# A change to a kernel

A Trainium2 kernel in raw Bass. Each change is traced through the code before it is run; then its result is given, and at the end why.

## The inputs

From the reference program:

~~~python
kernel_name = 'mk_recurrent_d2_jaxref_r8_0c68e0'
~~~

The reference program's inputs, by name, type and shape:

~~~text
L0_attn_x: float32 [16, 256, 128]
L0_attn_W: float32 [512, 128]
L0_attn_b: float32 [512]
L0_attn_ln_w: float32 [128]
L0_attn_ln_b: float32 [128]
L0_ffn_W_in: float32 [21840, 128]
L0_ffn_b_in: float32 [21840]
L0_ffn_W_out: float32 [128, 21840]
L1_attn_Wq: float32 [128, 128]
L1_attn_Wk: float32 [128, 128]
L1_attn_Wv: float32 [128, 128]
L1_attn_conv_q: float32 [128, 4]
L1_attn_conv_k: float32 [128, 4]
L1_attn_conv_v: float32 [128, 4]
L1_attn_Wb: float32 [16, 128]
L1_attn_Wa: float32 [16, 128]
L1_attn_A_log: float32 [16]
L1_attn_dt_bias: float32 [16]
L1_attn_Wg: float32 [128, 128]
L1_attn_norm_w: float32 [8]
L1_attn_Wo: float32 [128, 128]
L1_ffn_wqkv: float32 [2, 128, 1536]
L1_ffn_q_scale: float32 [2, 64]
L1_ffn_k_scale: float32 [2, 64]
L1_ffn_wo: float32 [2, 512, 128]
L1_ffn_ln_g: float32 [2, 128]
L1_ffn_ln_b: float32 [2, 128]
L1_ffn_w1: float32 [2, 128, 682]
L1_ffn_b1: float32 [2, 682]
L1_ffn_w2: float32 [2, 341, 128]
L1_ffn_b2: float32 [2, 128]
~~~

## The kernel

This version passes the check below. Parts that the changes do not touch are left out, as marked.

~~~python
from contextlib import ExitStack
import numpy as np
import concourse.bass as bass
from concourse import mybir
F32 = mybir.dt.float32
BF16 = mybir.dt.bfloat16
U32 = mybir.dt.uint32
I32 = mybir.dt.int32
ALU = mybir.AluOpType
ACT = mybir.ActivationFunctionType
AX = mybir.AxisListType
P = 128
B, T, D = 16, 256, 128
# ... lines 14 to 19 left out
TREES, FAN, DEPTH = 4, 4, 5
# ... lines 21 to 23 left out
PICK = TREES * FAN
ROW = 2 * FAN * D + FAN
NH, HD = 16, 8
# ... lines 27 to 29 left out
CT, CB = 64, 16
U0, A0, W0, K0, OPW = 0, 32, 48, 80, 112
LAYERS, HEADS, DH, WIN = 2, 8, 64, 64
INNER = HEADS * DH
HID = 341
HCH = [(0, 128), (128, 128), (256, 85)]
HB = 4
# ... lines 37 to 39 left out
EARLY0 = ("ident", "cols", "pen")
# ... lines 41 to 64 left out
        self.sem, self.per = ctx.semaphore(name), per
    def after(self, u, k=None):
        return u * self.per + (self.per if k is None else k)
class Chain:
    def __init__(self, ctx, nc, eng, name, per):
        self.sem, self.per, self.eng, self.n = ctx.semaphore(name), per, eng, 0
# ... lines 71 to 79 left out
    def link(self, ins):
        self.wait(self.mark(ins))
# ... lines 82 to 103 left out
def load_phase(nc, m, inp):
    with Phase(nc) as ctx:
# ... lines 106 to 110 left out
        def _(sp):
            for dst, src in pairs[:half]:
                sp.dma_start(dst, src).then_inc(loaded, 16)
            sp.wait_ge(loaded, 16 * len(pairs))
        @block.scalar
        def _(act):
            for dst, src in pairs[half:]:
                act.dma_start(dst, src).then_inc(loaded, 16)
            act.wait_ge(loaded, 16 * len(pairs))
RSQRT_OPS = 12
def rsqrt(dve, ch, out, v, add, half, bits, a, floor=None):
    if floor is None:
        ch.link(dve.tensor_scalar(half, v, add, 0.5, ALU.add, ALU.mult))
# ... lines 124 to 126 left out
    ch.link(dve.tensor_scalar(out.bitcast(I32), bits, -1.0, float(0x5F3759DF - 2 ** 31 - 2 ** 22), ALU.mult, ALU.add))
# ... lines 128 to 131 left out
def layer0_phase(nc, m, a):
    with Phase(nc) as ctx:
        sb = lambda n, s, d=F32: ctx.enter_context(nc.sbuf_tensor(n, s, d))
        ps = lambda n, s, d=F32: ctx.enter_context(nc.psum_tensor(n, s, d))
        st = lambda n, per=1: Step(ctx, nc, n, per)
        w = {k: sb(k, s) for k, s in SHAPES0.items() if k not in m and k != "pen"}
        xT = sb("l0_xT", [P, 3, GW])
        AT = sb("l0_AT", [P, 5, GW])
# ... lines 140 to 163 left out
        S = ps("l0_S", [P, GT, 256])
# ... lines 165 to 223 left out
        def _(pool):
# ... lines 225 to 231 left out
            def gather(L, r):
                if L == 4:
                    pool.wait_ge(idx4_ready.sem, idx4_ready.after(r // GT))
                    at = idx[4][:, r // GT % 2, r % GT * TREES:(r % GT + 1) * TREES]
                else:
                    pool.wait_ge(idx5_ready.sem, idx5_ready.after(r))
                    at = idx[5][:, r % 2, :]
                if r >= SLOTS:
                    pool.wait_ge(spread[L].sem, spread[L].after(r - SLOTS))
                for p in range(TREES):
                    pool.indirect_dma_start(rows[L][:, r % SLOTS, p, :], None, a[f"table{L}"],
                                            bass.IndirectOffsetOnAxis(ap=at[:, p:p + 1], axis=0)).then_inc(got[L][r % SLOTS].sem, 16)
            def sigmoids(h):
                pool.wait_ge(gate_kept.sem, gate_kept.after(h, 3))
                for z in (gi, gf):
                    pool.tensor_scalar(z[:], z[:], 0.5, 0.5, ALU.mult, ALU.add).then_inc(fi_ready.sem, 1)
            def scale(h):
                pool.wait_ge(n_ready.sem, n_ready.after(h))
                ch.link(pool.tensor_tensor(n_[:], n_[:], wide("lnw0"), ALU.mult))
                pool.tensor_tensor(n_[:], n_[:], wide("lnb0"), ALU.add).then_inc(affine.sem, 1)
# ... lines 252 to 261 left out
        def _(pe):
# ... lines 263 to 269 left out
            def turn_x(h):
                pe.wait_ge(xn_ready.sem, xn_ready.after(h))
                tp_free("x", h)
                for j in range(GT):
                    ins = pe.transpose(tp[:, j * P:(j + 1) * P], m["xn_tok"][:, h * GT + j, :], m["ident"][:])
                ins.then_inc(x_turned.sem, 1)
            def turn_c(h):
                pe.wait_ge(c_ready.sem, c_ready.after(h))
                tp_free("c", h)
                for j in range(GT):
                    ins = pe.transpose(tp[:, j * P:(j + 1) * P], c[:, j * P:(j + 1) * P], m["ident"][:])
                ins.then_inc(c_turned.sem, 1)
            def turn_m(h):
                pe.wait_ge(xn1_ready.sem, xn1_ready.after(h))
                tp_free("m", h)
                for j in range(GT):
                    ins = pe.transpose(tp[:, j * P:(j + 1) * P], m["xn_tok"][:, h * GT + j, :], m["ident"][:])
                ins.then_inc(m_turned.sem, 1)
            def gate(h, n):
# ... lines 289 to 294 left out
                else:
                    for j in range(GT):
                        at = slice(j * P, (j + 1) * P)
                        pe.matmul(gate_ps[:, at], m["ones"][0:1, :], w["bo0"][0:1, :], start=True, stop=False)
                        ins = pe.matmul(gate_ps[:, at], xT[:, h % 3, at], wq, start=False, stop=True)
# ... lines 300 to 310 left out
            def penalty(h, k):
# ... lines 312 to 315 left out
                for j in range(GT):
# ... lines 317 to 320 left out
                    for at in range(0, width_of(k), nodes):
                        ins = pe.matmul(log_ps[n % 2][at:at + nodes, j * P:(j + 1) * P], off, pen16[:], start=False, stop=True, skip_group_check=True)
                ins.then_inc(log_full.sem, 1)
            def weigh(h, k):
# ... lines 325 to 327 left out
                at = lambda q, j: AT[0:width_of(q), slot_of(q), j * P:(j + 1) * P]
                mm = lambda out, q, j, c0, c1, start: pe.matmul(out, at(q, j), w["top_out"][0:width_of(q), q, c0:c1], start=start, stop=True, skip_group_check=True)
# ... lines 330 to 349 left out
            def spread_rows(L, r):
                h, j = r // GT, r % GT
                out = acc[h % 2][:, j, :]
                if L == 4:
# ... lines 354 to 356 left out
                    pe.matmul(out, m["ident"][:], ftop[:, h % 2, j, :], start=(j == 0), stop=False, skip_group_check=True)
                for k in range(PICK):
# ... lines 359 to 361 left out
                    ins = pe.matmul(out, m["ident"][:], rows[L][:, r % SLOTS, p, (FAN + f) * D:(FAN + f + 1) * D],
# ... lines 363 to 399 left out
        def _(act):
# ... lines 401 to 403 left out
            def keep_xT(h):
# ... lines 405 to 407 left out
                act.copy(xT[:, h % 3, :], tp[:]).then_inc(xT_ready.sem, 1)
            def keep_m(h):
                act.wait_ge(m_turned.sem, m_turned.after(h))
                act.copy(m["xT_pad"][:, h * SG:(h + 1) * SG, TAPS - 1:], tp[:].rearrange("p (s t) -> p s t", t=T)).then_inc(m_kept.sem, 1)
            def keep_ftop(h):
# ... lines 413 to 416 left out
                act.copy(ftop[:, h % 2, :, :], S[:, :, PICK:PICK + D]).then_inc(ftop_kept.sem, 1)
# ... lines 418 to 488 left out
        def _(dve):
            ch = Chain(ctx, nc, dve, "l0_dve", 0)
            four = lambda ap: ap.rearrange("p (a f) -> p a f", f=FAN)
            def dots(L, r):
# ... lines 493 to 497 left out
                ch.link(dve.tensor_reduce(four(dot[L][:]), prod, AX.X, ALU.add))
                if r >= 2:
                    dve.wait_ge(act_ready[L].sem, act_ready[L].after(r - 2))
                dve.tensor_tensor(four(pick[L][:, r % 2, :]), four(dot[L][:]), rows[L][:, s, :, 2 * FAN * D:], ALU.add).then_inc(pick_ready[L].sem, 1)
            def moves(at, tiles, best, hits, ranked, move, read=None):
# ... lines 503 to 505 left out
                ch.link(dve.tensor_reduce(best, at, AX.X, ALU.max))
                spread_out = best.rearrange("p (j t) -> p j t", t=TREES).unsqueeze(3).broadcast_to(shape)
                ins = dve.tensor_tensor(split(hits), at, spread_out, ALU.is_equal)
# ... lines 509 to 516 left out
            def choose(h, d):
                if d == 0:
                    dve.wait_ge(weighed.sem, POS[h, 0] + 1)
                    at = tp[:, 0:GT * PICK].rearrange("p (j t f) -> p j t f", t=TREES, f=FAN)
                else:
                    dve.wait_ge(weighed.sem, POS[h, (0, 1, 3, 11)[d]] + 1)
                    c0 = (0, 160, 0, PICK + D)[d]
                    at = S[:, :, c0:c0 + PICK].rearrange("p j (t f) -> p j t f", f=FAN)
                moves(at, GT, mx[:], t1[:], t2[:], mw[:], (chosen[d], h))
# ... lines 526 to 530 left out
                if d < TOP - 1:
# ... lines 532 to 534 left out
                    dve.scalar_tensor_tensor(mask[d + 1][:], out.unsqueeze(2).broadcast_to(shape), float(OFF[d + 1]),
                                             nodes.unsqueeze(1).broadcast_to(shape), ALU.add, ALU.not_equal).then_inc(mask_ready[d + 1].sem, 1)
                else:
                    dve.tensor_tensor(idx[4][:, h % 2, :], out, w["base4"][:], ALU.add).then_inc(idx4_ready.sem, 1)
            def choose5(r):
                dve.wait_ge(act_ready[4].sem, act_ready[4].after(r))
                moves(actv[4][:, r % 2, :].rearrange("p (j t f) -> p j t f", j=1, f=FAN), 1, mx[:, 0:TREES], t1[:, 0:PICK], t2[:, 0:PICK], mw[:, 0:TREES])
                at = rel4[:, r // GT % 2, r % GT * TREES:(r % GT + 1) * TREES]
                ch.link(dve.scalar_tensor_tensor(rel5[:], at, float(FAN), mw[:, 0:TREES], ALU.mult, ALU.subtract))
                dve.tensor_tensor(idx[5][:, r % 2, :], rel5[:], w["base5"][:], ALU.add).then_inc(idx5_ready.sem, 1)
            def scan(h):
# ... lines 546 to 550 left out
                for s in range(SG):
                    at = slice(s * T, (s + 1) * T)
                    ins = dve.tensor_tensor_scan(c[:, at], gf[:, at], gz[:, at], 0.0, ALU.mult, ALU.add)
                ins.then_inc(c_ready.sem, 1)
            def norms(hx, hc, hm):
                if hm is not None:
                    x = m["x_tok"][:, hm * GT:(hm + 1) * GT, :]
                    dve.wait_ge(th_ready.sem, th_ready.after(hm))
                    ch.link(dve.scalar_tensor_tensor(ids(th[:]), go[:, hm % 3, :], 1.0, ids(th[:]), ALU.add, ALU.mult))
                    dve.wait_ge(t_ready.sem, t_ready.after(hm))
                    dve.scalar_tensor_tensor(t_[:], t_[:], 1.0, acc[hm % 2][:], ALU.add, ALU.mult).then_inc(acc_read.sem, 1)
                    dve.wait_ge(acc_read.sem, acc_read.after(hm))
                    ch.link(dve.tensor_tensor(t_[:], th[:], t_[:], ALU.mult))
                    dve.scalar_tensor_tensor(x, t_[:], 0.25, x, ALU.mult, ALU.add).then_inc(merged.sem, 1)
# ... lines 565 to 586 left out
                v = slice(cols[0], cols[-1] + 1)
# ... lines 588 to 622 left out
def prepare_phase(nc, m, scr, a):
    with Phase(nc) as ctx:
        sb = lambda n, s, d=F32: ctx.enter_context(nc.sbuf_tensor("pr_" + n, s, d))
        ps = lambda n: ctx.enter_context(nc.psum_tensor("pr_" + n, [P, GW], F32))
        st = lambda n, per=1: Step(ctx, nc, "pr_" + n, per)
# ... lines 628 to 654 left out
        field = lambda at, c, g: ops[:, c % 2, :, at:at + 32].rearrange("p n (i g d) -> p n i g d", g=2, d=HD)[:, :, :, g, :]
# ... lines 656 to 663 left out
        def _(sp):
# ... lines 665 to 668 left out
            for x, dst in (("a", za), ("b", zb)):
                for g in (0, 1):
                    sp.dma_start(dst[:, g, :], scr[x][8 * g:8 * g + 8].rearrange("b h t -> (b h) t")).then_inc(z_in.sem, 16)
# ... lines 672 to 724 left out
        def _(act):
            for h in range(NG):
                act.wait_ge(z_full.sem, z_full.after(h))
                act.copy(zst[:, h * SG:(h + 1) * SG, :], bank[6 + h % 2][0:2 * NH, :].rearrange("p (s t) -> p s t", t=T)).then_inc(z_kept.sem, 1)
# ... lines 729 to 770 left out
        def _(pool):
            ch = Chain(ctx, nc, pool, "pr_pool", 0)
            pool.wait_ge(gates_ready.sem, 1)
            for n, (c, g) in enumerate(groups):
# ... lines 775 to 792 left out
                pool.tensor_tensor(o[:, :, 1, :], o[:, :, 1, :], t, ALU.add).then_inc(pool_done.sem, 1)
                pool.wait_ge(pool_done.sem, pool_done.after(n))
        @block.vector
        def _(dve):
# ... lines 797 to 804 left out
            link(dve.tensor_scalar(u[:], e[:], 2.0, None, ALU.add))
# ... lines 806 to 809 left out
            for k in SOFT[-2:0:-1]:
                link(dve.scalar_tensor_tensor(p[:], p[:], k, w_[:], ALU.add, ALU.mult))
            link(dve.scalar_tensor_tensor(p[:], p[:], 1.0, zt[:], ALU.add, ALU.mult))
            link(dve.tensor_scalar(sp_[:], za[:], 0.0, None, ALU.max))
            dve.scalar_tensor_tensor(sp_[:], p[:], 2.0, sp_[:], ALU.mult, ALU.add).then_inc(sp_ready.sem, 1)
            dve.wait_ge(be_exp.sem, 1)
            link(dve.tensor_scalar(be[:], be[:], 1.0, None, ALU.add))
# ... lines 817 to 825 left out
            for n, (c, g) in enumerate(groups):
# ... lines 827 to 829 left out
                for k in (4, 2):
                    link(dve.tensor_tensor(sq[:, :, 0:k, :], sq[:, :, 0:k, :], sq[:, :, k:2 * k, :], ALU.add))
                dve.tensor_tensor(sq[:, :, 0, :], sq[:, :, 0, :], sq[:, :, 1, :], ALU.add).then_inc(ss_ready.sem, 1)
# ... lines 833 to 846 left out
                link(dve.tensor_reduce(L[:, b], th, AX.X, ALU.add))
# ... lines 848 to 851 left out
                link(dve.tensor_reduce(byt(mi[:, b]), tw, AX.X, ALU.add))
                link(dve.tensor_tensor(th, q[:, :, 1, :], K[:, :, 0, :], ALU.mult))
                link(dve.tensor_reduce(m21[:, b], th, AX.X, ALU.add))
# ... lines 855 to 864 left out
def local_weights_phase(nc, m):
    with Phase(nc) as ctx:
        ps = lambda n, s, d=F32: ctx.enter_context(nc.psum_tensor(n, s, d))
        st = lambda n, per=1: Step(ctx, nc, n, per)
# ... lines 869 to 872 left out
        def _(pe):
            for L in range(LAYERS):
                for side in (0, 1):
                    for k, (at, w) in enumerate(HCH):
                        c = COLS["lnb1"] + L
                        n = 6 * L + 3 * side + k
                        ins = pe.matmul(bias_ps[0:w, n:n + 1], m["w1"][:, L, side * HID + at:side * HID + at + w],
# ... lines 880 to 882 left out
        def _(pool):
            pool.tensor_copy(m["ident16"][:], m["ident"][:])
            pool.tensor_copy(m["mask16"][:], m["mask"][:])
        @block.vector
        def _(dve):
# ... lines 888 to 891 left out
            for w, ks in ((P, (0, 1)), (HCH[2][1], (2,))):
                pick = lambda ap: ap.rearrange("p (a k) -> p a k", k=3)[0:w, :, ks[0]:ks[-1] + 1]
                dve.tensor_tensor(pick(m["b1"][:]), pick(bias_ps[:, 0:6 * LAYERS]),
                                  pick(m["cols"][:, COLS["b1"]:COLS["b1"] + 6 * LAYERS]), ALU.add)
def local_phase(nc, m, scr):
    U = LAYERS * B
    with Phase(nc) as ctx:
        sb = lambda n, s, d=F32: ctx.enter_context(nc.sbuf_tensor("lo_" + n, s, d))
        ps = lambda n: ctx.enter_context(nc.psum_tensor("lo_" + n, [P, 512], F32))
        st = lambda n, per=1: Step(ctx, nc, "lo_" + n, per)
        NP = HEADS // 2
        hT = sb("hT", [P, 2, T])
        sq = sb("sq", [P, 2, 2 * INNER])
# ... lines 905 to 907 left out
        c1, c2 = sb("c1", [P, 2, 2 * INNER]), sb("c2", [P, 2, 2 * INNER])
        V, VE = sb("V", [P, 3, 2, INNER]), sb("VE", [P, 2, INNER])
        qT, kT = sb("qT", [P, 2, NP, T]), sb("kT", [P, 2, NP, T])
        prob, pT = sb("prob", [P, 2, 2, NP, P]), sb("pT", [P, 2, 2, NP, P])
        nmx, sums, rsum = sb("nmx", [P, 2, 2, NP]), sb("sums", [P, 2, 2 * NP]), sb("rsum", [P, 2, 2 * NP])
        oT = sb("oT", [P, 2, NP, T])
        y1 = sb("y1", [P, T + 1])
        sqx, lnv, rstd, hn = sb("sqx", [P, T]), sb("lnv", [P, T]), sb("rstd", [P, T]), sb("hn", [P, T])
        gg = sb("gg", [P, 3, T])
        yT, y2 = sb("yT", [P, B, T]), sb("y2", [P, T])
        NR = CB // 2
        ops, qo = sb("de_ops", [P, 2, NR, OPW]), sb("de_qo", [P, 2, 2, 2, NR, 2 * HD])
        S = sb("de_S", [P, NR, 2 * HD * HD])
        kS, outer = sb("de_kS", [P, 3, 2, HD, HD]), sb("de_outer", [P, 2, 2, HD, HD])
        part = sb("de_part", [P, 2 * HD * HD])
        pred, dv = sb("de_pred", [P, 32]), sb("de_dv", [P, 32])
        qS, o_, osq = sb("de_qS", [P, 2, HB * 2 * HD * HD]), sb("de_o", [P, 2, 2, HB, 2 * HD]), sb("de_osq", [P, 2, HB, 2 * HD])
        oss, olog, orms = sb("de_oss", [P, 4 * HB]), sb("de_olog", [P, 4 * HB]), sb("de_orms", [P, 4 * HB])
        turned = sb("de_turned", [P, 2, 2, HD, CB])
        q_ps, k_ps, v_ps, ft_ps, o_ps, h_ps = (ps(n) for n in ("q_ps", "k_ps", "v_ps", "ft_ps", "o_ps", "h_ps"))
        s_ps = ctx.enter_context(nc.psum_tensor("lo_s_ps", [P, 2, NP * P], F32))
        consts = st("consts")
# ... lines 930 to 936 stand in the diff
        var_full, rstd_ready, hn_ready = st("var_full"), st("rstd_ready"), st("hn_ready")
        g_full, gg_ready, u_ready, w2_full, y2_ready = st("g_full", 3), st("gg_ready", 3), st("u_ready", 3), st("w2_full"), st("y2_ready")
        t_full, t_kept = st("t_full"), st("t_kept")
        ops_in, qo_in, o_stored = ([st(f"de_{k}{z}", n) for z in (0, 1)] for k, n in (("ops_in", 16), ("qo_in", 16), ("o_stored", 32)))
        S_ready, qS_read, o_ready, oss_ready, orms_ready, o_normed = (st("de_" + k) for k in ("S_ready", "qS_read", "o_ready", "oss_ready", "orms_ready", "o_normed"))
        olog_ready, o_summed = st("de_olog_ready"), st("de_o_summed")
        turn_bank = lambda kind, k: o_ps if (kind, k) == ("qk", 2) or (kind, k) == ("prob", 3) else h_ps if (kind, k) == ("prob", 2) else ft_ps
        NH_ = NB // HB
        block = ctx.block()
        col = lambda k, i=0: m["cols"][:, COLS[k] + i:COLS[k] + i + 1]
        yin = lambda u: m["xT_pad"][:, u, TAPS - 1:] if u < B else yT[:, u - B, :]
        live = lambda *us: [0 <= u < U for u in us]
        @block.sync
        def _(sp):
            def load(c):
                if c >= 2:
                    sp.wait_ge(S_ready.sem, S_ready.after(NR * (c - 1) - 1))
                    sp.wait_ge(o_ready.sem, o_ready.after(2 * (c - 2) + 1))
                at = c * CB // CT
                r = (c * NR % (CT // 2)) * 2 * HD
                sp.dma_start(ops[:, c % 2].rearrange("p n x -> p (n x)"), scr["ops"][c]).then_inc(ops_in[c % 2].sem, 16)
                sp.dma_start(qo[:, c % 2].rearrange("p k i n x -> p (k i) (n x)"), scr["qo"][at].rearrange("p k i x -> p (k i) x")[:, :, r:r + NR * 2 * HD]).then_inc(qo_in[c % 2].sem, 16)
# ... lines 959 to 972 left out
            def store(c):
                sp.wait_ge(o_normed.sem, o_normed.after(2 * c + 1))
                for g in (0, 1):
                    dst = scr["o"][8 * g:8 * g + 8].rearrange("b (h v) t -> (b h) v t", v=HD)[:, :, c * CB:(c + 1) * CB]
                    sp.dma_start(dst, turned[:, c % 2, g]).then_inc(o_stored[c % 2].sem, 16)
# ... lines 978 to 987 left out
                    split_v(t - 1)
                if t >= 3 and t % 2 and (t - 3) // 2 < T // CB:
                    store((t - 3) // 2)
            for z in (0, 1):
                sp.wait_ge(o_stored[z].sem, o_stored[z].after(T // CB // 2 - 1))
        @block.tensor
        def _(pe):
            pe.wait_ge(consts.sem, 1)
            def project(u, i):
                if i == 0:
                    pe.wait_ge(hT_in[u % 2].sem, hT_in[u % 2].after(u // 2))
                n = 2 * u + i
                if n:
                    pe.wait_ge(parts.sem, n)
                at = slice(i * P, (i + 1) * P)
                for k, dst in ((0, q_ps), (1, k_ps)):
                    ins = pe.matmul(dst[:], hT[:, u % 2, at], m["wqkv"][:, u // B, k * INNER:(k + 1) * INNER], start=True, stop=True)
                ins.then_inc(qk_full.sem, 1)
                if n:
                    pe.wait_ge(v_kept.sem, n)
                if i == 0 and u >= 3:
# ... lines 1009 to 1016 stand in the diff
                        pe.wait_ge(pt_kept.sem, pt_kept.after(v - 1, 2))
# ... lines 1018 to 1032 stand in the diff
                    pe.matmul(s_ps[:, e, :], m["ident16"][:], flat(m["mask16"][:, j]), start=True, stop=False, skip_group_check=True)
                for k in range(NP):
                    for w in (0, 1):
                        for e in (0, 1):
                            r = slice(64 * e, 64 * e + 64)
                            q0 = (2 * j + w) * WIN
                            out = s_ps[64 * w:64 * w + 64, e, k * P:(k + 1) * P]
                            if w:
                                keys = kT[r, par, k, j * P:(j + 1) * P]
                            elif j:
                                keys = kT[r, par, k, WIN:3 * WIN].rearrange("p (w t) -> p w t", t=WIN)[:, ::-1, :]
                            else:
                                keys, out = kT[r, par, k, 0:WIN], out[:, 0:WIN]
                            ins = pe.matmul(out, qT[r, par, k, q0:q0 + WIN], keys, start=False, stop=True, skip_group_check=True)
                ins.then_inc(s_full.sem, 1)
            def turn_prob(v, j, e):
# ... lines 1049 to 1055 stand in the diff
                    pe.wait_ge(pt_kept.sem, pt_kept.after(v, 1))
                elif dst is h_ps:
                    if v:
# ... lines 1059 to 1065 stand in the diff
                    ins = pe.transpose(dst[:, k * P:(k + 1) * P], prob[:, j, e, k, :], m["ident"][:])
                ins.then_inc(pt_full.sem, 1)
            def weigh(v, j):
                par = v % 2
                pe.wait_ge(pt_kept.sem, pt_kept.after(v, 2 * j + 2))
                pe.wait_ge(v_kept.sem, v_kept.after(v))
                if j:
                    pe.wait_ge(VE_in[par].sem, VE_in[par].after(v // 2))
                if 2 * v + j:
                    pe.wait_ge(o_kept.sem, 2 * v + j)
                for k in range(NP):
                    for e in (0, 1):
                        hd = slice((2 * k + e) * DH, (2 * k + e + 1) * DH)
                        if j == 0:
                            ins = pe.matmul(o_ps[64 * e:64 * e + 64, k * P:(k + 1) * P], V[:, v % 3, 0, hd], pT[:, 0, e, k, :], start=True, stop=True)
                        else:
                            for w, src in ((0, VE[:, par, hd]), (1, V[:, v % 3, 1, hd])):
                                ins = pe.matmul(o_ps[64 * e:64 * e + 64, k * P + w * WIN:k * P + (w + 1) * WIN], src,
                                                pT[:, 1, e, k, w * WIN:(w + 1) * WIN], start=True, stop=True)
                ins.then_inc(pv_full.sem, 1)
            def out_proj(w):
                pe.wait_ge(o_kept.sem, o_kept.after(w))
# ... lines 1088 to 1100 left out
            def hidden(w, k):
                at, n = HCH[k]
                if k == 0:
                    pe.wait_ge(hn_ready.sem, hn_ready.after(w))
                elif k == 1:
                    last = min(w + 2, U - 1)
                    pe.wait_ge(v_kept.sem, v_kept.after(last))
                    if w:
                        pe.wait_ge(u_ready.sem, u_ready.after(w - 1, 2))
                else:
                    if w + 1 < U:
                        pe.wait_ge(pt_kept.sem, pt_kept.after(w + 1, 2))
                    else:
                        pe.wait_ge(t_kept.sem, t_kept.after(w - 1 - B))
                dst = (h_ps, v_ps, ft_ps)[k]
                for side in (0, 1):
                    ins = pe.matmul(dst[0:n, side * T:(side + 1) * T], m["w1"][:, w // B, side * HID + at:side * HID + at + n], hn[:], start=True, stop=True)
                ins.then_inc(g_full.sem, 1)
            def contract(x):
                pe.wait_ge(u_ready.sem, u_ready.after(x))
                for k, (at, n) in enumerate(HCH):
                    ins = pe.matmul(h_ps[:, 0:T], m["w2"][0:n, x // B, k, :], gg[0:n, k, :], start=(k == 0), stop=(k == 2))
                ins.then_inc(w2_full.sem, 1)
# ... lines 1124 to 1130 stand in the diff
            for t in range(U + 3):
                u, v, w, x = t, t - 1, t - 2, t - 3
                lu, lv, lw, lx = live(u, v, w, x)
                if lu:
                    project(u, 0)
                if lv:
                    turn_qk(v, 0, 0)
                if lx:
                    contract(x)
                if lv:
                    turn_qk(v, 0, 1)
                    turn_qk(v, 1, 0)
                    scores(v, 0)
                    turn_qk(v, 1, 1)
                if lw:
                    turn_prob(w, 1, 0)
                    turn_prob(w, 1, 1)
                if lx and x >= B:
                    turn_out(x)
                if lw:
                    weigh(w, 1)
                if lu:
# ... lines 1153 to 1156 left out
                if lv:
# ... lines 1158 to 1160 left out
                if lv:
# ... lines 1162 to 1166 left out
                if lv:
# ... lines 1168 to 1171 left out
        def _(act):
            ch = Chain(ctx, nc, act, "lo_act", 1)
            def squares(u, i):
                n = 2 * u + i
                act.wait_ge(qk_full.sem, n + 1)
                if n >= 2:
                    act.wait_ge(parts.sem, n - 1)
                act.activation(sq[:, i, 0:INNER], q_ps[:], ACT.Square)
                act.activation(sq[:, i, INNER:], k_ps[:], ACT.Square).then_inc(sq_ready.sem, 1)
            def keep_v(u, i):
# ... lines 1182 to 1186 left out
                act.copy(V[:, u % 3, i, :], v_ps[:]).then_inc(v_kept.sem, 1)
# ... lines 1188 to 1196 left out
                                             scale=rn[:, v % 2, j, 2 * k + e:2 * k + e + 1], bias=nmx[:, j, e, k:k + 1], accum_out=sums[:, j, e * NP + k:e * NP + k + 1])
                    ins.then_inc(prob_ready.sem, 1)
            def keep_pT(v, j, e):
                act.wait_ge(pt_full.sem, pt_full.after(v, 2 * j + e + 1))
                if v:
                    act.wait_ge(pv_full.sem, pv_full.after(v - 1, j + 1))
                act.copy(flat(pT[:, j, e, :, :]), turn_bank("prob", 2 * j + e)[:]).then_inc(pt_kept.sem, 1)
            def keep_o(v, j):
                act.wait_ge(pv_full.sem, pv_full.after(v, j + 1))
                if v >= 2:
                    act.wait_ge(wo_full.sem, wo_full.after(v - 2))
                act.copy(oT[:, v % 2, :, j * P:(j + 1) * P], o_ps[:].rearrange("p (k t) -> p k t", t=P)).then_inc(o_kept.sem, 1)
            def square_c(w):
                act.wait_ge(xc_full.sem, xc_full.after(w))
                if w:
                    act.wait_ge(var_full.sem, var_full.after(w - 1))
                act.activation(sqx[:], h_ps[:, 0:T], ACT.Square).then_inc(sqx_ready.sem, 1)
            def root(w):
                ch.begin(w)
                act.wait_ge(var_full.sem, var_full.after(w))
                ch.link(act.activation(lnv[:], h_ps[:, T:2 * T], ACT.Ln, bias=col("eps5")))
                if w:
# ... lines 1219 to 1224 stand in the diff
                act.wait_ge(ss_logged.sem, ss_logged.after(u))
                if u >= 2:
                    act.wait_ge(rot_ready.sem, rot_ready.after(u - 2))
                act.activation(rn[:, u % 2, :, :].rearrange("p a h -> p (a h)"), lns[:], ACT.Exp, scale=-0.5).then_inc(rn_ready.sem, 1)
            def gelu(w, k):
                at, n = HCH[k]
                act.wait_ge(g_full.sem, g_full.after(w, k + 1))
                if w:
                    act.wait_ge(w2_full.sem, w2_full.after(w - 1))
                src = (h_ps, v_ps, ft_ps)[k]
                c = 6 * (w // B) + 3 + k
                act.activation(gg[0:n, k, :], src[0:n, T:2 * T], ACT.Gelu, bias=m["b1"][0:n, c:c + 1]).then_inc(gg_ready.sem, 1)
            def o_roots(h):
                act.wait_ge(oss_ready.sem, oss_ready.after(h))
                if h:
                    act.wait_ge(o_normed.sem, o_normed.after(h - 1))
                act.activation(olog[:], oss[:], ACT.Ln, scale=1.0 / HD, bias=col("eps5")).then_inc(olog_ready.sem, 1)
                act.wait_ge(olog_ready.sem, olog_ready.after(h))
                act.activation(orms[:], olog[:], ACT.Exp, scale=-0.5).then_inc(orms_ready.sem, 1)
            def keep_out(x):
                act.wait_ge(t_full.sem, t_full.after(x - B))
                act.copy(sized(m["xn_tok"][:, (x - B) * 2:(x - B) * 2 + 2, :]), ft_ps[:, 0:T]).then_inc(t_kept.sem, 1)
            for t in range(U + 3):
                u, v, w, x = t, t - 1, t - 2, t - 3
                lu, lv, lw, lx = live(u, v, w, x)
                act.preload_act_table_set("natural_log_exp_and_others")
                if 0 <= t - 2 < NH_:
                    o_roots(t - 2)
                if lw:
                    exps(w, 1)
# ... lines 1255 to 1260 stand in the diff
                if lx and x >= B:
                    keep_out(x)
# ... lines 1263 to 1268 stand in the diff
                    keep_v(u, 1)
                if lw:
                    square_c(w)
                if lv:
                    keep_pT(v, 0, 0)
                if lw:
                    root(w)
                if lv:
                    keep_pT(v, 0, 1)
                if lu:
                    norm_roots(u)
                if lw:
                    gelu(w, 0)
                    gelu(w, 1)
                if lv:
                    keep_o(v, 0)
                if lw:
                    gelu(w, 2)
        @block.gpsimd
        def _(pool):
            ch = Chain(ctx, nc, pool, "lo_pool", 2)
            chd = Chain(ctx, nc, pool, "de_pool", 0)
# ... lines 1291 to 1297 left out
            by_key = lambda n, at, c: ops[:, n // NR % 2, n % NR, at:at + 16 * c].rearrange("p (i g k) -> p i g k", g=2, k=HD).unsqueeze(3).broadcast_to([P, c, 2, HD, HD])
            def recur(n):
                p, r = n // NR % 2, n % NR
                if r == 0:
                    pool.wait_ge(ops_in[p].sem, ops_in[p].after(n // NR // 2))
                now, new = S[:, n % NR], S[:, (n + 1) % NR]
                both = now.rearrange("p (g v k) -> p g v k", g=2, k=HD).unsqueeze(1).broadcast_to([P, 3, 2, HD, HD])
                link(pool.tensor_tensor(kS[:], both, by_key(n, U0, 3), ALU.mult))
                z = kS[:, 0:2].rearrange("p i g v k -> p (i g v) k")
                link(pool.tensor_tensor(z[:, :, 0:4], z[:, :, 0:4], z[:, :, 4:8], ALU.add))
                link(pool.tensor_tensor(z[:, :, 0:2], z[:, :, 0:2], z[:, :, 2:4], ALU.add))
                link(pool.tensor_tensor(pred[:], z[:, :, 0], z[:, :, 1], ALU.add))
                link(pool.tensor_tensor(dv[:], ops[:, p, r, W0:W0 + 32], pred[:], ALU.subtract))
                link(pool.tensor_tensor(outer[:], dv[:].rearrange("p (i g v) -> p i g v", g=2, v=HD).unsqueeze(4).broadcast_to([P, 2, 2, HD, HD]), by_key(n, K0, 2), ALU.mult))
                z = outer[:].rearrange("p i g v k -> p i (g v k)")
                link(pool.tensor_tensor(part[:], z[:, 0], z[:, 1], ALU.add))
                if n >= NR - 1:
                    pool.wait_ge(qS_read.sem, qS_read.after((n + 1 - NR) // HB))
                pool.tensor_tensor(new, part[:], kS[:, 2].rearrange("p g v k -> p (g v k)"), ALU.add).then_inc(S_ready.sem, 1)
                pool.wait_ge(S_ready.sem, S_ready.after(n))
            def rotate(u):
                ch.begin(u)
                recur(HB * u)
# ... lines 1321 to 1327 stand in the diff
                        pool.wait_ge(rn_ready.sem, rn_ready.after(u))
                    z = c1[:, i, INNER:].rearrange("p (h j) -> p h j", j=DH)
                    pool.tensor_tensor(z, z, rn[:, u % 2, i, HEADS:].unsqueeze(2).broadcast_to([P, HEADS, DH]), ALU.mult).then_inc(rot_ready.sem, 1)
                    pool.wait_ge(rot_ready.sem, rot_ready.after(u, i + 1))
            for u in range(U):
                rotate(u)
        @block.vector
        def _(dve):
            ss_summed = st("ss_summed")
            chp = Chain(ctx, nc, dve, "lo_dve_prob", 2)
            chd, chm = Chain(ctx, nc, dve, "de_dve", 0), Chain(ctx, nc, dve, "lo_dve_max", 0)
            def query(h):
                p, n0 = h // 2 % 2, HB * (h % 2)
                dve.wait_ge(qo_in[p].sem, qo_in[p].after(h // 4))
                dve.wait_ge(S_ready.sem, S_ready.after(HB * h + HB - 2))
                states = S[:, n0:n0 + HB].rearrange("p n (g v k) -> p (n g) v k", g=2, k=HD)
                for i in (0, 1):
                    q = qo[:, p, 0, i, n0:n0 + HB, :].rearrange("p n (g k) -> p (n g) k", k=HD).unsqueeze(2).broadcast_to([P, 2 * HB, HD, HD])
                    ins = dve.tensor_tensor(qS[:, i].rearrange("p (a v k) -> p a v k", v=HD, k=HD), states, q, ALU.mult)
                ins.then_inc(qS_read.sem, 1)
                dve.wait_ge(qS_read.sem, qS_read.after(h))
            def answer(h, part):
                p, n0 = h // 2 % 2, HB * (h % 2)
                o = o_[:, h % 2]
                if part == 0:
                    dve.tensor_reduce(o.rearrange("p i n x -> p (i n x)"), qS[:].rearrange("p i (a k) -> p (i a) k", k=HD), AX.X, ALU.add).then_inc(o_summed.sem, 1)
                    return
                dve.wait_ge(o_summed.sem, o_summed.after(h))
                dve.tensor_tensor(o, o, qo[:, p, 1, :, n0:n0 + HB, :], ALU.add).then_inc(o_ready.sem, 1)
                dve.wait_ge(o_ready.sem, o_ready.after(h))
                chd.link(dve.tensor_tensor(osq[:], o, o, ALU.mult))
                if h:
                    dve.wait_ge(orms_ready.sem, orms_ready.after(h - 1))
                dve.tensor_reduce(oss[:], osq[:].rearrange("p i n (g v) -> p (i n g) v", v=HD), AX.X, ALU.add).then_inc(oss_ready.sem, 1)
            def o_normalise(h):
                c = h // 2
                dve.wait_ge(orms_ready.sem, orms_ready.after(h))
                if c >= 2:
                    dve.wait_ge(o_stored[c % 2].sem, o_stored[c % 2].after(c // 2 - 1))
                at = 2 * HB * (h % 2)
# ... lines 1368 to 1379 stand in the diff
                if i == 0 and u:
                    dve.wait_ge(ss_floored.sem, ss_floored.after(u - 1))
                ins = dve.tensor_reduce(ss[:, i, :], sq[:, i, :].rearrange("p (h j) -> p h j", j=DH), AX.X, ALU.add)
                if i:
                    ins.then_inc(ss_summed.sem, 1)
                    dve.wait_ge(ss_summed.sem, ss_summed.after(u))
            def floors(u):
                if u:
                    dve.wait_ge(ss_logged.sem, ss_logged.after(u - 1))
                dve.tensor_scalar(ssf[:], ss[:].rearrange("p a h -> p (a h)"), 1e-24, None, ALU.max).then_inc(ss_floored.sem, 1)
            def parts_of(u, i):
                n = 2 * u + i
                if u:
                    dve.wait_ge(f2_full.sem, f2_full.after(u - 1, 2 * i + 2))
                tab = m["tab"]
                dve.wait_ge(sq_ready.sem, n + 1)
                for a, src in ((0, q_ps), (1, k_ps)):
                    pj = src[:].rearrange("p (h j) -> p h j", j=DH)
                    w = slice(a * INNER, (a + 1) * INNER)
                    d1 = c1[:, i, w].rearrange("p (h j) -> p h j", j=DH)
                    d2 = c2[:, i, w].rearrange("p (h j) -> p h j", j=DH)
                    tb = lambda c, j0, j1: tab[:, u // B, a, c, i, j0:j1].unsqueeze(1).broadcast_to([P, HEADS, j1 - j0])
# ... lines 1402 to 1405 left out
                ins.then_inc(parts.sem, 1)
            def maxima(v, j):
                dve.wait_ge(s_full.sem, s_full.after(v, j + 1))
# ... lines 1409 to 1424 left out
                z = s_ps[:].rearrange("p e (k t) -> p (e k) t", t=P)
                dve.tensor_tensor(prob[:, j].rearrange("p e k t -> p (e k) t"), z, rsum[:, j, :].unsqueeze(2).broadcast_to([P, 2 * NP, P]), ALU.mult).then_inc(pn_ready.sem, 1)
            def residual(w):
                dve.wait_ge(wo_full.sem, wo_full.after(w))
                dve.tensor_tensor(y1[:, 1:T + 1], yin(w), h_ps[:, 0:T], ALU.add).then_inc(y1_ready.sem, 1)
            def normed(w):
                dve.wait_ge(rstd_ready.sem, rstd_ready.after(w))
                if w:
                    dve.wait_ge(g_full.sem, g_full.after(w - 1))
                dve.scalar_tensor_tensor(hn[:], h_ps[:, 0:T], col("lng", w // B), rstd[:], ALU.mult, ALU.mult).then_inc(hn_ready.sem, 1)
            def gate(w, k):
                at, n = HCH[k]
                dve.wait_ge(gg_ready.sem, gg_ready.after(w, k + 1))
                src = (h_ps, v_ps, ft_ps)[k]
                c = 6 * (w // B) + k
                dve.scalar_tensor_tensor(gg[0:n, k, :], src[0:n, 0:T], m["b1"][0:n, c:c + 1], gg[0:n, k, :], ALU.add, ALU.mult).then_inc(u_ready.sem, 1)
            def output(x):
                dve.wait_ge(w2_full.sem, w2_full.after(x))
                if x > B:
                    dve.wait_ge(t_full.sem, t_full.after(x - 1 - B))
                dst = yT[:, x, :] if x < B else y2[:]
                dve.scalar_tensor_tensor(dst, h_ps[:, 0:T], col("b2", x // B), y1[:, 1:T + 1], ALU.add, ALU.add).then_inc(y2_ready.sem, 1)
# ... lines 1447 to 1465 stand in the diff
                    sums_of(u, 0)
                if lw:
                    residual(w)
                if lv:
# ... lines 1470 to 1475 stand in the diff
                    query(t - 1)
                if 0 <= t - 2 < NH_:
                    o_normalise(t - 2)
                if lu:
                    sums_of(u, 1)
                    floors(u)
                if lv:
                    maxima(v, 1)
                if lw:
                    gate(w, 0)
                    gate(w, 1)
                if 0 <= t - 1 < NH_:
                    answer(t - 1, 0)
                if lw:
                    gate(w, 2)
                if 0 <= t - 1 < NH_:
                    answer(t - 1, 1)
def finish_phase(nc, m, scr, out):
    with Phase(nc) as ctx:
        sb = lambda n, s, d=F32: ctx.enter_context(nc.sbuf_tensor("fi_" + n, s, d))
        ps = lambda n: ctx.enter_context(nc.psum_tensor("fi_" + n, [P, GW], F32))
        st = lambda n, per=1: Step(ctx, nc, "fi_" + n, per)
# ... lines 1498 to 1518 left out
        def _(pe):
# ... lines 1520 to 1523 left out
            def out_(g):
# ... lines 1525 to 1527 left out
                for j in range(GT):
                    at = slice(j * P, (j + 1) * P)
                    ins = pe.matmul(out_ps[g % 2][:, at], u[:, g % 2, at], m["WoT"][:], start=True, stop=True)
# ... lines 1531 to 1548 left out
        def _(dve):
# ... lines 1550 to 1556 left out
            for g in range(NG):
# ... lines 1558 to 1566 left out
                dve.tensor_tensor(toks(y[:, g % 2, :]), toks(y[:, g % 2, :]), x[:, g * GT:(g + 1) * GT, :], ALU.add).then_inc(y_ready.sem, 1)
def layer1(nc, m, x_scope, a, out):
    with ExitStack() as ctx:
        scr = {k: nc.dram_tensor("scratch_" + k, s, F32, kind="Internal").ap() for k, s in SCRATCH.items()}
# ... lines 1571 to 1578 left out
        with ExitStack() as c:
# ... lines 1580 to 1582 left out
            with ExitStack() as c2:
                for k, s in SHAPES1.items():
                    m3[k] = c2.enter_context(nc.sbuf_tensor(k, s, F32))
# ... lines 1586 to 1598 left out
def lay_out(v):
# ... lines 1600 to 1609 left out
    at = [(FAN ** d - 1) // (FAN - 1) for d in range(DEPTH + 2)]
    lv = lambda w, d: w[:, at[d]:at[d + 1]]
    top_in = np.concatenate([lv(w_in, d).reshape(-1, D) for d in range(TOP)])
    top_out = np.concatenate([lv(w_out, d).reshape(-1, D) for d in range(TOP)])
# ... lines 1614 to 1621 left out
    bias = np.concatenate([lv(b_in, d).reshape(-1) for d in range(TOP)])[place]
# ... lines 1623 to 1625 left out
    for k in range(12):
        d = 0 if k == 0 else 1 if k == 1 else 2 if k < 4 else 3
        first = (0, PICK, 80, 208)[k] if k < 4 else 336 + (k - 4) * P
        z = slice(first, first + min(P, TREES * FAN ** (d + 1)))
        parts = [hits[z], top_out[z]] if d == 2 else [top_out[z], hits[z]]
        a["top_out"][:z.stop - z.start, k] = np.concatenate(parts, axis=1)
        a["top_bias"][:z.stop - z.start, k] = bias[z]
    for d in (4, 5):
        n = TREES * FAN ** d
        a[f"table{d}"] = np.concatenate([lv(w_in, d).reshape(n, -1), lv(w_out, d).reshape(n, -1), lv(b_in, d).reshape(n, -1)], axis=1)
# ... lines 1636 to 1649 left out
    a["wo"] = v["L1_ffn_wo"].reshape(LAYERS, INNER // P, P, D).transpose(2, 0, 1, 3)
# ... lines 1651 to 1656 left out
    a["ident"] = np.eye(P, dtype=f)
# ... lines 1658 to 1686 left out
SHAPES0 = dict(
    cols=[P, NCOL], ident=[P, P], pen=[P, P], top_in=[P, TOPW], top_out=[P, 12, D + PICK], top_bias=[P, 12],
# ... lines 1689 to 1693 left out
SHAPES2 = dict(
    wqkv=[P, LAYERS, 3 * INNER], wo=[P, LAYERS, INNER // P, D], w1=[P, LAYERS, 2 * HID],
# ... lines 1696 to 1702 left out
def program(nc, a, out):
    tok = lambda ap: ap.rearrange("(n p) d -> p n d", p=P)
    with ExitStack() as keep:
        res = lambda k, s: keep.enter_context(nc.sbuf_tensor(k, s, F32))
        m = {k: res(k, s) for k, s in dict(cols=[P, NCOL], ident=[P, P], ones=[1, P], xn_tok=[P, NT, D], xT_pad=[P, B, PADT]).items()}
# ... lines 1708 to 1725 left out
~~~

## The check

Each version is built for the chip and then run in the instruction-level simulator with its race detector on. The run must end, and the outputs must be finite and agree with the reference within bounds. A version can fail by a data race, a semaphore race, a deadlock, NaN or inf, wrong values, a read of memory that it has not written, or a refusal by the build. The simulator fills memory that was never written with NaN and refuses most reads of bytes that still belong to an earlier tile. The race detector takes semaphore waits and drains, with what follows from them, as order. Queue order serves between TensorE's matmuls and transposes, except in the row-tile case below; on another engine it does not order a compute instruction's write after an earlier compute instruction's read, whatever the distance. It also counts as data races, when nothing orders them, two engines on one PSUM bank and 32-partition quadrant, reads included; two matmuls from different row tiles of one tiling mode into one bank and quadrant; and two Pool instructions in which different Q7 cores both read or both write the same 16 partitions, the cores being counted from each operand's start partition. A wait on an engine's compute instruction covers its earlier compute instructions. Most reads of SBUF or PSUM bytes last written under another tensor's name are refused, padding included.

## Change 1, to the kernel above

~~~diff
--- before.py
+++ after.py
@@ -930,7 +930,8 @@
         hT_in, VE_in = ([st(f"{n}_in{z}", 32) for z in (0, 1)] for n in ("hT", "VE"))
         qk_full, v_full, sq_ready, v_kept, parts = st("qk_full", 2), st("v_full", 2), st("sq_ready", 2), st("v_kept", 2), st("rot_parts", 2)
         rn_ready, rot_ready = st("rn_ready"), st("rot_ready", 2)
-        f2_full, f2_kept = st("qk_turned", 4), st("qk_kept", 4)
+        f2_full, q_kept, k_kept = st("qk_turned", 4), st("q_kept", 2), st("k_kept", 2)
+        q_summed = st("q_summed", 2)
         s_full, mx_ready, prob_ready, pn_ready = st("s_full", 2), st("mx_ready", 2), st("prob_ready", 4), st("pn_ready", 2)
         pt_full, pt_kept, pv_full, o_kept = st("pt_full", 4), st("pt_kept", 4), st("pv_full", 2), st("o_kept", 2)
         wo_full, y1_ready, xc_full, sqx_ready = st("wo_full"), st("y1_ready"), st("xc_full"), st("sqx_ready")
@@ -1009,8 +1010,10 @@
                     pe.wait_ge(u_ready.sem, u_ready.after(u - 3, 2))
                 pe.matmul(v_ps[:], hT[:, u % 2, at], m["wqkv"][:, u // B, 2 * INNER:], start=True, stop=True).then_inc(v_full.sem, 1)
             def turn_qk(v, i, w):
-                if w == 0:
+                if w:
                     pe.wait_ge(rot_ready.sem, rot_ready.after(v, i + 1))
+                else:
+                    pe.wait_ge(q_summed.sem, q_summed.after(v, i + 1))
                 dst = turn_bank("qk", 2 * i + w)
                 if (i, w) == (0, 0):
                     if v:
@@ -1018,15 +1021,20 @@
                     if v >= 2:
                         pe.wait_ge(u_ready.sem, u_ready.after(v - 2))
                 elif dst is ft_ps:
-                    pe.wait_ge(f2_kept.sem, f2_kept.after(v, 2 if i else 1))
+                    if i:
+                        pe.wait_ge(k_kept.sem, k_kept.after(v, 1))
+                    else:
+                        pe.wait_ge(q_kept.sem, q_kept.after(v, 1))
                 elif v:
                     pe.wait_ge(o_kept.sem, o_kept.after(v - 1, 1))
                 for k in range(NP):
-                    ins = pe.transpose(dst[:, k * P:(k + 1) * P], c1[:, i, w * INNER + k * P:w * INNER + (k + 1) * P], m["ident"][:])
+                    out, at = dst[:, k * P:(k + 1) * P], slice(w * INNER + k * P, w * INNER + (k + 1) * P)
+                    ins = pe.transpose(out, c1[:, i, at], m["ident"][:])
                 ins.then_inc(f2_full.sem, 1)
             def scores(v, j):
                 par = v % 2
-                pe.wait_ge(f2_kept.sem, f2_kept.after(v, 2 * j + 2))
+                pe.wait_ge(q_kept.sem, q_kept.after(v, j + 1))
+                pe.wait_ge(k_kept.sem, k_kept.after(v, j + 1))
                 if 2 * v + j:
                     pe.wait_ge(pn_ready.sem, 2 * v + j)
                 for e in (0, 1):
@@ -1049,7 +1057,7 @@
                 pe.wait_ge(pn_ready.sem, pn_ready.after(v, j + 1))
                 dst = turn_bank("prob", 2 * j + e)
                 if (j, e) == (0, 0):
-                    pe.wait_ge(f2_kept.sem, f2_kept.after(v))
+                    pe.wait_ge(k_kept.sem, k_kept.after(v))
                     if v - 2 >= B:
                         pe.wait_ge(t_kept.sem, t_kept.after(v - 2 - B))
                 elif (j, e) == (0, 1):
@@ -1059,7 +1067,7 @@
                         pe.wait_ge(y2_ready.sem, y2_ready.after(v - 1))
                 else:
                     if v + 1 < U:
-                        pe.wait_ge(f2_kept.sem, f2_kept.after(v + 1, 3))
+                        pe.wait_ge(q_kept.sem, q_kept.after(v + 1))
                     else:
                         pe.wait_ge(o_kept.sem, o_kept.after(v, 1))
                 for k in range(NP):
@@ -1124,7 +1132,7 @@
             def turn_out(x):
                 pe.wait_ge(y2_ready.sem, y2_ready.after(x))
                 if x + 2 < U:
-                    pe.wait_ge(f2_kept.sem, f2_kept.after(x + 2))
+                    pe.wait_ge(k_kept.sem, k_kept.after(x + 2))
                 for i in (0, 1):
                     ins = pe.transpose(ft_ps[:, i * P:(i + 1) * P], y2[:, i * P:(i + 1) * P], m["ident"][:])
                 ins.then_inc(t_full.sem, 1)
@@ -1219,6 +1227,11 @@
                     act.wait_ge(hn_ready.sem, hn_ready.after(w - 1))
                 act.activation(rstd[:], lnv[:], ACT.Exp, scale=-0.5).then_inc(rstd_ready.sem, 1)
                 ch.end()
+            def keep_q(v, i):
+                act.wait_ge(f2_full.sem, f2_full.after(v, 2 * i + 1))
+                if v >= 2:
+                    act.wait_ge(s_full.sem, s_full.after(v - 2))
+                act.copy(qT[:, v % 2, :, i * P:(i + 1) * P], turn_bank("qk", 2 * i)[:].rearrange("p (k t) -> p k t", t=P)).then_inc(q_kept.sem, 1)
             def norm_roots(u):
                 act.wait_ge(ss_floored.sem, ss_floored.after(u))
                 act.activation(lns[:], ssf[:], ACT.Ln).then_inc(ss_logged.sem, 1)
@@ -1255,6 +1268,8 @@
                 if lu:
                     squares(u, 0)
                     keep_v(u, 0)
+                if lv:
+                    keep_q(v, 0)
                 if lw:
                     keep_pT(w, 1, 0)
                     keep_pT(w, 1, 1)
@@ -1263,6 +1278,7 @@
                 if lw:
                     keep_o(w, 1)
                 if lv:
+                    keep_q(v, 1)
                     exps(v, 0)
                 if lu:
                     squares(u, 1)
@@ -1321,7 +1337,7 @@
                 recur(HB * u + 1)
                 for i in (0, 1):
                     pool.wait_ge(parts.sem, parts.after(u, i + 1))
-                    ch.link(pool.tensor_tensor(c1[:, i, :], c1[:, i, :], c2[:, i, :], ALU.add))
+                    ch.link(pool.tensor_tensor(c1[:, i, INNER:], c1[:, i, INNER:], c2[:, i, INNER:], ALU.add))
                     if i == 0:
                         recur(HB * u + 2)
                         recur(HB * u + 3)
@@ -1368,12 +1384,14 @@
                 dst = turned[:, c % 2, :, :, at:at + 2 * HB].rearrange("p g v (n i) -> p i n g v", i=2)
                 r = orms[:].rearrange("p (i n g) -> p i n g", i=2, g=2).unsqueeze(4).broadcast_to([P, 2, HB, 2, HD])
                 dve.tensor_tensor(dst, o_[:, h % 2].rearrange("p i n (g v) -> p i n g v", v=HD), r, ALU.mult).then_inc(o_normed.sem, 1)
-            def keep_qk(v, i, w):
-                dve.wait_ge(f2_full.sem, f2_full.after(v, 2 * i + w + 1))
+            def keep_k(v, i):
+                dve.wait_ge(f2_full.sem, f2_full.after(v, 2 * i + 2))
                 if v >= 2:
                     dve.wait_ge(s_full.sem, s_full.after(v - 2))
-                dst = kT if w else qT
-                dve.tensor_copy(dst[:, v % 2, :, i * P:(i + 1) * P], turn_bank("qk", 2 * i + w)[:].rearrange("p (k t) -> p k t", t=P)).then_inc(f2_kept.sem, 1)
+                dve.tensor_copy(kT[:, v % 2, :, i * P:(i + 1) * P], turn_bank("qk", 2 * i + 1)[:].rearrange("p (k t) -> p k t", t=P)).then_inc(k_kept.sem, 1)
+            def sum_q(u, i):
+                dve.wait_ge(parts.sem, parts.after(u, i + 1))
+                dve.tensor_tensor(c1[:, i, 0:INNER], c1[:, i, 0:INNER], c2[:, i, 0:INNER], ALU.add).then_inc(q_summed.sem, 1)
             def sums_of(u, i):
                 n = 2 * u + i
                 dve.wait_ge(sq_ready.sem, n + 1)
@@ -1447,19 +1465,17 @@
             for t in range(U + 3):
                 u, v, w, x = t, t - 1, t - 2, t - 3
                 lu, lv, lw, lx = live(u, v, w, x)
-                if lv:
-                    keep_qk(v, 0, 0)
                 if lx:
                     output(x)
                 if lv:
-                    keep_qk(v, 0, 1)
+                    keep_k(v, 0)
                 if lw:
                     normalise(w, 1)
                 if lv:
-                    keep_qk(v, 1, 0)
-                    keep_qk(v, 1, 1)
+                    keep_k(v, 1)
                 if lu:
                     parts_of(u, 0)
+                    sum_q(u, 0)
                 if lv:
                     maxima(v, 0)
                 if lu:
@@ -1470,6 +1486,7 @@
                     normalise(v, 0)
                 if lu:
                     parts_of(u, 1)
+                    sum_q(u, 1)
                 if lw:
                     normed(w)
                 if 0 <= t - 1 < NH_:
~~~

### Trace

1. The hunks in order.
 - Semaphores: `f2_kept` (per 4) becomes `q_kept` and `k_kept` (per 2 each), and `q_summed` (per 2) is new.
 - `turn_qk`: the w=1 turn waits on `rot_ready`, the w=0 turn on `q_summed`. Its ft_ps guard becomes `q_kept.after(v, 1)` for i=0 and `k_kept.after(v, 1)` for i=1. The transpose slice is only rewritten.
 - `scores`: waits on both new semaphores at j+1.
 - `turn_prob`: (0,0) waits on `k_kept.after(v)`, (1,1) on `q_kept.after(v + 1)`.
 - `turn_out`: waits on `k_kept.after(x + 2)`.
 - ACT: `keep_q` copies ft_ps or o_ps into qT. It is called after `keep_v(u, 0)` for i=0 and after `keep_o(w, 1)` for i=1.
 - Pool: `rotate` adds only the k half, `INNER:`.
 - DVE: `keep_k` replaces `keep_qk`, `sum_q` adds the q half of c1 and c2, and the loop calls move.

2. Pool's chain. Is its count broken by the narrower add? There is still one `ch.link` per i, two per `rotate`, and the chain was built with per=2. Both operands are [P, 512] in SBUF. The count holds.

3. q sum, read after write. `parts_of(u, i)` ends in `ins.then_inc(parts.sem, 1)`, and `sum_q` waits `parts.after(u, i + 1)` before reading c1 and c2. For u=0, i=0 the target is 1, for u=0, i=1 it is 2, for u=31, i=1 it is 64. The Trainium skill page on VectorE says the DRAIN does not protect a same-engine read after write, so this wait is needed, and it is there.

4. q sum, write after read. Can `parts_of(u, i)` overwrite c2 while `sum_q(u-1, i)` still reads it? DVE queue order does not serve. `parts_of` waits `f2_full.after(u - 1, 2 * i + 2)`; PE's turn (i, 0) for u-1 came before that count, and it waited `q_summed.after(u-1, i+1)`. The order goes DVE to PE to DVE. For the k half the same count includes turn (i, 1), which waited `rot_ready`, after Pool's reads. Both halves are ordered.

5. The two halves of c1. Pool writes `c1[:, i, INNER:]` and DVE writes `c1[:, i, 0:INNER]`, which are disjoint bytes. PE reads the first half after `q_summed` and the second after `rot_ready`. No overlap exists between these two adds.

6. Bank ft_ps. Turn (0,0) writes it and `keep_q(v, 0)` reads it on ACT after f2_full 4v+1. Turn (0,1) waits q_kept 2v+1, which is that read. `keep_k(v, 0)` reads after 4v+2, and turn (1,1) waits k_kept 2v+1. `keep_k(v, 1)` reads after 4v+4, and `turn_prob(v,0,0)` and `turn_out` wait k_kept 2v+2. Among these turns and copies each writer is held behind the last reader, and ACT's copy and DVE's are kept apart through PE, so these accesses do not meet on the bank.

7. Bank o_ps and the qT copy. Turn (1,0) writes o_ps after `o_kept.after(v - 1, 1)`. `keep_q(v, 1)` reads it after f2_full 4v+3. `turn_prob(w,1,1)` with w=v-1 writes o_ps next, waiting `q_kept.after(w + 1)` = 2(w+1)+2 = 2v+2. As protection for the bytes this is correct. qT's slot v%2 is rewritten after `s_full.after(v - 2)`, so the reads by `scores(v-2, ·)` are finished. ACT may read PSUM and write fp32 SBUF.

8. Who supplies that q_kept count, and when does ACT reach it? Each `keep_q` increments once, so 2v+2 is `keep_q(v, 1)`. After the table preload and `o_roots`, ACT's order in a step is `exps(w, 1)`, `squares(u, 0)`, `keep_v(u, 0)`, `keep_q(v, 0)`, `keep_pT(w, 1, 0)`, `keep_pT(w, 1, 1)`, `keep_out`, `keep_o(w, 1)`, and only then `keep_q(v, 1)`. The second copy stands behind work that consumes what `turn_prob(w,1,1)` makes. This needs running with numbers.

9. Step t=0: u=0 only, with no `keep_q`. Step t=1: u=1, v=0, w=-1. The `lw` blocks are skipped, so `keep_q(0, 0)` and `keep_q(0, 1)` run and q_kept=2. PE's two `turn_prob(0,0,·)` bring pt_full to 2, by the counts that `keep_pT(0,0,·)` expects. The calls themselves are in left-out lines. Nothing blocks here.

10. Step t=2: u=2, v=1, w=0.
 - PE runs turn (1;0,0), f2_full=5. ACT's `keep_q(1, 0)` waits 5 and gives q_kept=3.
 - PE runs turn (0,1), f2_full=6, then turn (1,0), f2_full=7, after o_kept 1. Then come `scores(1, 0)`, which needs q_kept 3 and k_kept 3, and turn (1,1).
 - PE runs `turn_prob(0,1,0)` into h_ps, and pt_full becomes 3.
 - PE reaches `turn_prob(0,1,1)`. The bank is `turn_bank("prob", 3)`, o_ps, so the final else branch applies. `v + 1 < U` is 1 < 32, so it waits q_kept ≥ 4.
 - ACT passes `keep_pT(0, 1, 0)` at pt_full 3. It then stops in `keep_pT(0, 1, 1)` at `pt_full.after(v, 2 * j + e + 1)` = 4.

11. Can either side be released otherwise? pt_full goes from 3 to 4 only by `turn_prob(0,1,1)`, as the `turn_prob(1,0,·)` calls belong to the v=1 part later in PE's stream. q_kept goes from 3 to 4 only by `keep_q(1, 1)`, which ACT's in-order queue holds behind `keep_pT(0, 1, 1)`. PE waits for ACT and ACT for PE. Formerly the count came from `keep_qk(v, 1, 0)` on DVE, a separate queue that did not stand behind ACT's copy; moving it to ACT closes the cycle.

12. The other new waits, for an earlier stop. `keep_k(v, 0)` and `keep_k(v, 1)` need f2_full 4v+2 and 4v+4, with `normalise(w, 1)` between them. That depends on `scores(w, 1)`, issued in the preceding step. DVE reaches `sum_q(u, 0)` after these, and PE's turns use the `q_summed` of the step before. No cycle appears among them.

13. Weighing. The new accesses to c1, c2, qT, ft_ps and o_ps are ordered, and no illegal operand appears. The cycle at t=2 depends on no timing: PE waits for q_kept 4, ACT for pt_full 4, each ahead of the other's increment. Steps 0 and 1 show no printed fault before it. The forecast is that the run stops in the local phase, with PE and ACT waiting on each other.

Verdict before the run: it deadlocks (chance of passing: 2 in 100).

### Result

The version deadlocked.

~~~text
DeadlockException: Deadlock detected!
simulate(): machine quiescent with 19 timeline(s) still parked — deadlock:
  Core 0: PE waits for ACT, ACT waits for PE.
  Core 0: PE is stuck at I-9440 (Matmult, kernel.py:1074): lo_q_kept (Sem22
~~~

## Trying a fix

Steps 10 and 11 found this. The stuck Matmult at line 1074 is the transpose behind `turn_prob`'s `q_kept` wait, and `lo_q_kept` (Sem22) is that semaphore. The message is cut before its counts. The repair tried puts `keep_q(v, 1)` ahead of `keep_pT(w, 1, 1)`.

~~~diff
--- before.py
+++ after.py
@@ -1271,4 +1271,5 @@
                 if lv:
                     keep_q(v, 0)
+                    keep_q(v, 1)
                 if lw:
                     keep_pT(w, 1, 0)
@@ -1279,5 +1280,4 @@
                     keep_o(w, 1)
                 if lv:
-                    keep_q(v, 1)
                     exps(v, 0)
                 if lu:
~~~

Turn (1,0) precedes both `turn_prob(w, 1, ·)` calls on PE and needs only `keep_q(v, 0)`, the prior step's `keep_o` and sums, so ACT can reach `q_kept` 2v+2 first. Counts, banks and space stay the same. The risk is that ACT's earlier wait for `f2_full` 4v+3 meets a left-out dependency through Pool or DVE, or that a race hidden behind the stop shows. The printed waits suggest neither. Chance of passing: 88 in 100.

The patched version passed the check.

The run confirms that the cycle is gone and that no other fault shows in the simulator; the patched version was not run on a chip. The patch cures the fault and keeps the change whole. `keep_pT(w, 1, 0)` now stands behind the `f2_full` 4v+3 wait too, but its own `pt_full` count comes from `turn_prob(w, 1, 0)`, which already follows turn (1,0) on PE. The forecast's "needs only" is false: turn (1,0) also follows turn (0,1), which waits on `rot_ready`, and `contract(x)`, which waits on `u_ready`.

## Why change 1 failed

A later increment on an in-order queue cannot release an earlier wait of that queue. The rule comes from the code and from the Trainium skill page on PSUM, which calls ScalarE's queue strict FIFO. Before the change `keep_qk(v, 1, 0)` ran on DVE, so its count did not stand behind ACT's `keep_pT`. A chip should hang too, since the cycle is of real semaphore waits; the failing version was not run on one.

The trace in hindsight. Steps 8, 10 and 11 decided it, and a recount gives their numbers again. Three places, among others, rest on left-out lines: step 9, where PE's calls of `turn_prob(0,0,·)` are not printed; step 11, which puts the `turn_prob(1,0,·)` calls "later in PE's stream"; and step 12, which has `scores(w, 1)` issued in the preceding step. The failing run settles that PE and ACT stop on each other at a q_kept wait. The orderings closed in steps 3 to 7, and the absence of another cycle in step 12, are supported by the pass of the patched version, in the simulator only.

To carry over. When an instruction that increments a semaphore moves to another engine, list each wait on that semaphore. Check that, on the new engine's in-order queue, the moved instruction does not stand behind one that needs, directly or through other engines, what that waiter or a later instruction of the waiter's queue produces.
